# A change to a kernel

A Trainium2 kernel in Tile for eight cores. Each change is traced through the code before it is run; then its result is given, and at the end why.

## The inputs

From the reference program:

~~~python
kernel_name = 'mk_hybrid_d1_jaxref_r8_ab27fc'
~~~

The reference program's inputs, by name, type and shape, before any split over the cores:

~~~text
L0_attn_a_x: bfloat16 [8, 512, 128]
L0_attn_a_W_in: bfloat16 [128, 256]
L0_attn_a_b_in: bfloat16 [256]
L0_attn_a_W_gate: bfloat16 [128, 256]
L0_attn_a_b_gate: bfloat16 [256]
L0_attn_a_conv_w: bfloat16 [256, 1, 4]
L0_attn_a_conv_b: bfloat16 [256]
L0_attn_a_A_log: bfloat16 [256, 16]
L0_attn_a_D_skip: bfloat16 [256]
L0_attn_a_W_delta: bfloat16 [256, 256]
L0_attn_a_b_delta: bfloat16 [256]
L0_attn_a_W_B: bfloat16 [256, 16]
L0_attn_a_W_C: bfloat16 [256, 16]
L0_attn_a_W_out: bfloat16 [256, 128]
L0_attn_a_b_out: bfloat16 [128]
L0_attn_b_w_qkv: bfloat16 [128, 384]
L0_attn_b_b_qkv: bfloat16 [384]
L0_attn_b_w_out: bfloat16 [128, 128]
L0_attn_b_b_out: bfloat16 [128]
L0_ffn_wg: bfloat16 [8, 128]
L0_ffn_bg: bfloat16 [8]
L0_ffn_Wgate: bfloat16 [8, 512, 128]
L0_ffn_Wup: bfloat16 [8, 512, 128]
L0_ffn_Wdown: bfloat16 [8, 128, 512]
~~~

## The kernel

This version passes the check below.

~~~python
from contextlib import ExitStack
import numpy as np
import ml_dtypes
from concourse import mybir
F32, BF, HF = mybir.dt.float32, mybir.dt.bfloat16, mybir.dt.float16
AF = mybir.ActivationFunctionType
OP = mybir.AluOpType
AX = mybir.AxisListType
NEG = -1e30
SCALE = 8 ** -0.5
LIMIT = 60.0
def input_shard_spec():
    every = (("core_a", "core_b", "hbm"), None, None)
    return {k: every for k in ("L0_attn_a_x", "L0_ffn_Wgate", "L0_ffn_Wup", "L0_ffn_Wdown")}
def _consts():
    eye = np.eye(128)
    j = np.arange(128)[:, None]
    i = np.arange(256)[None, :] - 64
    inside = (np.abs(i - j) <= 64) & (j % 32 != 0)
    win = np.where(inside, 0.0, NEG)
    bd = np.kron(np.eye(8), np.ones((16, 1)))
    sel = np.kron(np.ones((4, 1)), np.kron(np.eye(4), np.ones((8, 1))))
    hsel = np.kron(np.eye(16), np.ones((8, 1)))
    onehot = np.zeros((128, 16, 128))
    onehot[np.arange(16), np.arange(16)] = 1
    sthot = np.zeros((128, 2, 128))
    for t in range(2):
        for hh in range(8):
            sthot[8 * t + hh, t, 16 * hh : 16 * hh + 16] = 1
    full = np.zeros((128, 4, 512))
    for b in range(4):
        qi = np.arange(128)[:, None] + 128 * b
        kj = np.arange(512)[None, :]
        full[:, b] = np.where((kj % 32 == 0) | (np.abs(qi - kj) <= 64), 0.0, NEG)
    edge = np.concatenate([inside[:64, :128], inside[64:, 128:]], axis=0)
    near = [eye, bd, sel, hsel, np.where(inside, 1.0, 0.0), np.where(edge, 1.0, 0.0)]
    far = [onehot.reshape(128, 2048), sthot.reshape(128, 256), full.reshape(128, 2048), win, np.where(edge, 0.0, NEG)]
    return [np.concatenate(t, axis=1).astype(ml_dtypes.bfloat16) for t in (near, far)]
def kernel(tc, ins, outs):
    nc = tc.nc
    I = {k[3:]: v for k, v in ins.items()}
    V, S, G, T, SY = nc.vector, nc.scalar, nc.gpsimd, nc.tensor, nc.sync
    EN = mybir.EngineType
    near_np, far_np = _consts()
    near_d = nc.inline_tensor(near_np, name="near")
    far_d = nc.inline_tensor(far_np, name="far")
    with (
        tc.sbuf_pool(name="w", bufs=1) as wp,
        tc.sbuf_pool(name="t", bufs=2) as tp,
        tc.psum_pool(name="ps", bufs=2) as pp,
        tc.psum_pool(name="pw", bufs=3) as pq_,
    ):
        def ps(shape=(128, 512), dt=F32):
            return pp.tile(list(shape), dt, name="ps", tag="ps")
        def pw(shape=(128, 2, 512), dt=F32):
            return pq_.tile(list(shape), dt, name="pw", tag="pw")
        def col(h):
            return slice(256 * h, 256 * h + 256)
        neghalf = wp.tile([128, 2], F32, name="neghalf")
        G.memset(neghalf[:], -0.5)
        xz = [wp.tile([128, 516], HF, name=f"xz{k}") for k in range(2)]
        for z in xz:
            G.memset(z[:, 0:4], 0.0)
        dAs = [wp.tile([128, 2, 512], F32, name=f"dA{k}") for k in range(4)]
        for d in dAs:
            G.memset(d[:, :, 0:1], 0.0)
        zero = wp.tile([128, 512], BF, name="zero")
        V.memset(zero[:], 0.0)
        ones = wp.tile([1, 128], BF, name="ones")
        V.memset(ones[:], 1.0)
        warm = wp.tile([1, 2], F32, name="warm")
        V.memset(warm[:], 0.0)
        x0 = wp.tile([128, 4, 128], BF, name="x0")
        for b, eng in ((0, SY), (2, S)):
            eng.dma_start(out=x0[:, b : b + 2, :], in_=I["attn_a_x"][0, 128 * b : 128 * b + 256, :].rearrange("(p b) d -> p b d", b=2))
        alog = wp.tile([128, 2, 16], BF, name="alog")
        SY.dma_start(out=alog[:], in_=I["attn_a_A_log"][:, :].rearrange("(k p) n -> p k n", p=128))
        near = wp.tile([128, near_np.shape[1]], BF, name="near")
        SY.dma_start(out=near[:], in_=near_d[:, :])
        cuts = ((0, 128), (128, 136), (136, 140), (140, 156), (156, 412), (412, 540))
        identb, bd, sel, hsel, win01, edge01 = (near[:, a:b] for a, b in cuts)
        convw = wp.tile([128, 2, 4], BF, name="convw")
        G.dma_start(out=convw[:], in_=I["attn_a_conv_w"][:, :, :].rearrange("(k p) o t -> p k (o t)", p=128))
        vrow = wp.tile([10, 128], BF, name="vrow")
        w_in = wp.tile([128, 256], BF, name="w_in")
        w_bc = wp.tile([128, 2, 32], BF, name="w_bc")
        def vload(k, nm, eng):
            eng.dma_start(out=vrow[2 * k : 2 * k + 2, :], in_=I["attn_a_" + nm][:].rearrange("(k p) -> k p", p=128))
        vload(0, "b_in", SY)
        SY.dma_start(out=w_in[:], in_=I["attn_a_W_in"][:, :])
        G.dma_start(out=w_bc[:, :, 0:16], in_=I["attn_a_W_B"][:, :].rearrange("(k p) n -> p k n", p=128))
        G.dma_start(out=w_bc[:, :, 16:32], in_=I["attn_a_W_C"][:, :].rearrange("(k p) n -> p k n", p=128))
        vload(2, "b_gate", SY)
        vload(4, "D_skip", SY)
        w_delta = wp.tile([128, 2, 256], BF, name="w_delta")
        SY.dma_start(out=w_delta[:], in_=I["attn_a_W_delta"][:, :].rearrange("(k p) n -> p k n", p=128))
        raw = wp.tile([128, 3, 4, 128], BF, name="raw")
        for m, nm in enumerate(("ffn_Wgate", "ffn_Wup")):
            SY.dma_start(out=raw[:, m, :, :], in_=I[nm][0, :, :].rearrange("(k p) d -> p k d", p=128))
        SY.dma_start(out=raw[:, 2, :, :].rearrange("p k h -> p (k h)"), in_=I["ffn_Wdown"][0, :, :])
        w_gate = wp.tile([128, 256], BF, name="w_gate")
        row = wp.tile([1, 392], BF, name="row")
        vrow2 = wp.tile([10, 128], BF, name="vrow2")
        ba_out, bb_out, bv_row, bg_row = row[:, 0:128], row[:, 128:256], row[:, 256:384], row[:, 384:392]
        w_out = wp.tile([128, 2, 128], BF, name="w_out")
        w_qkv = wp.tile([128, 384], BF, name="w_qkv")
        w_o = wp.tile([128, 128], BF, name="w_o")
        far = wp.tile([128, far_np.shape[1]], BF, name="far")
        onehot = far[0:16, 0:2048].rearrange("p (h k) -> p h k", h=16)
        sthot = far[0:16, 2048:2304].rearrange("p (t k) -> p t k", t=2)
        maskfull = far[:, 2304:4352].rearrange("p (b k) -> p b k", b=4)
        win, edge = far[:, 4352:4608], far[:, 4608:4736]
        def late_loads():
            SY.dma_start(out=w_gate[:], in_=I["attn_a_W_gate"][:, :])
            SY.dma_start(out=row[:, 0:128], in_=I["attn_a_b_out"][:].rearrange("(o d) -> o d", o=1))
            SY.dma_start(out=row[:, 128:256], in_=I["attn_b_b_out"][:].rearrange("(o d) -> o d", o=1))
            SY.dma_start(out=row[:, 256:384], in_=I["attn_b_b_qkv"][256:384].rearrange("(o d) -> o d", o=1))
            SY.dma_start(out=row[:, 384:392], in_=I["ffn_bg"][:].rearrange("(o d) -> o d", o=1))
            SY.dma_start(out=vrow2[0:2, :], in_=I["attn_b_b_qkv"][0:256].rearrange("(k p) -> k p", p=128))
            SY.dma_start(out=vrow2[2:10, :], in_=I["ffn_wg"][:, :])
            SY.dma_start(out=w_out[:], in_=I["attn_a_W_out"][:, :].rearrange("(k p) n -> p k n", p=128))
            SY.dma_start(out=w_qkv[:], in_=I["attn_b_w_qkv"][:, :])
            SY.dma_start(out=w_o[:], in_=I["attn_b_w_out"][:, :])
            SY.dma_start(out=far[:], in_=far_d[:, :])
        def keep_warm(n, width=512, bank=pw):
            p = bank((128, 1, 512))
            for k in range(n):
                T.matmul(p[:, 0, 0:width], zero[:, 0:128], zero[:, 0:width], start=True, stop=True)
        manual = ExitStack()
        manual.enter_context(tc.manual_schedule(engines={EN.PE, EN.Activation, EN.DVE, EN.Pool}))
        def ln_steps(x, xn, h):
            st = tp.tile([128, 2, 6], F32, name="st")
            mv = tp.tile([128, 2, 2], F32, name="mv")
            rs = tp.tile([128, 2], F32, name="rs")
            for b in range(2):
                V.bn_stats(st[:, b, :], x[:, 2 * h + b, :])
            for b in range(2):
                V.bn_aggr(mv[:, b, :], st[:, b, :])
            V.tensor_scalar(out=rs[:], in0=mv[:, :, 1], scalar1=1e-5, scalar2=None, op0=OP.add)
            G.tensor_tensor(out=rs[:], in0=rs[:], in1=neghalf[:, 0:2], op=OP.pow)
            yield
            for b in range(2):
                V.tensor_scalar(
                    out=xn[:, 2 * h + b, :], in0=x[:, 2 * h + b, :], scalar1=mv[:, b, 0:1], scalar2=rs[:, b : b + 1],
                    op0=OP.subtract, op1=OP.mult,
                )
            yield
        def layernorm(x, xn, h):
            for _ in ln_steps(x, xn, h):
                pass
        def alt(h, b):
            return slice(256 * h + b, 256 * h + 256, 2)
        def turn_steps(xn, o, h, copy=S.copy):
            pt = ps((128, 2, 128), HF)
            for b in range(2):
                T.transpose(pt[:, b, :], xn[:, 2 * h + b, :], identh[:])
            copy(o[:, col(h)].rearrange("p (t b) -> p b t", b=2), pt[:])
            yield
        def transposed(xn, o, h):
            for _ in turn_steps(xn, o, h):
                pass
        def steps(*gens):
            for g in gens:
                yield from g
        def finish(g):
            for _ in g:
                pass
        xn0 = wp.tile([128, 4, 128], HF, name="xn0")
        xT = wp.tile([128, 512], HF, name="xT")
        act = wp.tile([128, 2, 512], HF, name="act")
        sg = wp.tile([128, 2, 512], HF, name="sg")
        delta = wp.tile([128, 2, 512], F32, name="delta")
        u = wp.tile([128, 2, 512], HF, name="u")
        uT = wp.tile([128, 2, 4, 128], HF, name="uT")
        Btok = wp.tile([128, 4, 16], F32, name="Btok")
        identh = wp.tile([128, 128], HF, name="identh")
        negA = wp.tile([128, 2, 16], F32, name="negA")
        convf = wp.tile([128, 2, 4], F32, name="convf")
        dgw = wp.tile([128, 2, 5, 128], BF, name="dgw")
        vec = wp.tile([128, 10], F32, name="vec")
        wts = wp.tile([128, 8, 3, 4, 128], BF, name="wts")
        wgt, wut, wdt = (wts[:, :, m, :, :] for m in range(3))
        mine = wp.tile([128, 3, 4, 128], BF, name="mine")
        b_in, conv_b, b_gate, b_delta, d_skip = (vec[:, 2 * k : 2 * k + 2] for k in range(5))
        keep_warm(9)
        S.activation(warm[:, 1:2], warm[:, 0:1], AF.Exp)
        vload(1, "conv_b", S)
        vload(3, "b_delta", S)
        l0, l1 = ln_steps(x0, xn0, 0), ln_steps(x0, xn0, 1)
        next(l0)
        V.tensor_copy(identh[:], identb)
        next(l1)
        S.activation(negA[:], alog[:], AF.Exp)
        S.activation(warm[:, 1:2], warm[:, 0:1], AF.Silu)
        next(l0)
        V.tensor_copy(convf[:], convw[:])
        def tap(eng, dt, k):
            if eng is S:
                S.mul(dgw[:, dt, k, :], identb, convf[:, dt, k : k + 1])
            else:
                eng.tensor_scalar(out=dgw[:, dt, k, :], in0=identb, scalar1=convf[:, dt, k : k + 1], scalar2=None, op0=OP.mult)
        def in_proj(h):
            c = slice(4 + 256 * h, 260 + 256 * h)
            pzs = [ps((128, 256)) if h else pw((128, 256)) for _ in range(2)]
            for dt in range(2):
                T.matmul(pzs[dt][:], w_in[:, 128 * dt : 128 * dt + 128], xT[:, col(h)], start=True, stop=True)
            V.tensor_scalar(out=xz[0][:, c], in0=pzs[0][:], scalar1=b_in[:, 0:1], scalar2=None, op0=OP.add)
            S.activation(xz[1][:, c], pzs[1][:], AF.Identity, bias=b_in[:, 1:2])
        for k in (2, 3):
            tap(G, 1, k)
        next(l1)
        transposed(xn0, xT, 0)
        tap(S, 1, 0)
        p = ps((128, 10), BF)
        T.transpose(p[:], vrow[:], identb[:10, :10])
        V.tensor_copy(vec[:], p[:])
        keep_warm(1, 256)
        for k in range(4):
            tap(V, 0, k)
        in_proj(0)
        transposed(xn0, xT, 1)
        tap(S, 1, 1)
        keep_warm(1, 256)
        def conv(h):
            pc = pw((128, 2, 256))
            for dt in range(2):
                for k in range(4):
                    T.matmul(pc[:, dt, :], dgw[:, dt, k, :], xz[dt][:, 1 + k + 256 * h : 257 + k + 256 * h], start=k == 0, stop=k == 3)
            for dt in range(2):
                S.activation(act[:, dt, col(h)], pc[:, dt, :], AF.Silu, bias=conv_b[:, dt : dt + 1])
        def turn_weights(m):
            pt = ps((128, 4, 128), BF)
            for k in range(4):
                T.transpose(pt[:, k, :], raw[:, m, k, :], identb)
            V.tensor_copy(mine[:, m, :, :], pt[:])
        def in_tokens(h):
            pb = ps((128, 2, 16))
            for b in range(2):
                for k in range(2):
                    T.matmul(pb[:, b, :], act[:, k, 256 * h + 128 * b : 256 * h + 128 * b + 128], w_bc[:, k, 0:16], start=k == 0, stop=k == 1)
            V.tensor_copy(Btok[:, 2 * h : 2 * h + 2, :], pb[:])
        conv(0)
        in_proj(1)
        conv(1)
        V.tensor_scalar(out=negA[:], in0=negA[:], scalar1=-1.0, scalar2=None, op0=OP.mult)
        for dt in range(2):
            V.tensor_scalar(out=dgw[:, dt, 4, :], in0=identb, scalar1=d_skip[:, dt : dt + 1], scalar2=None, op0=OP.mult)
        pd = pw()
        def step_sizes(h):
            for dt in range(2):
                for k in range(2):
                    T.matmul(pd[:, dt, col(h)], w_delta[:, k, 128 * dt : 128 * dt + 128], act[:, k, col(h)], start=k == 0, stop=k == 1)
        step_sizes(0)
        in_tokens(0)
        turn_weights(0)
        turn_weights(1)
        step_sizes(1)
        in_tokens(1)
        pcr = ps((16, 512))
        for k in range(2):
            T.matmul(pcr[:], w_bc[:, k, 16:32], act[:, k, :], start=k == 0, stop=k == 1)
        crow = wp.tile([16, 512], HF, name="crow")
        V.tensor_copy(crow[:], pcr[:])
        cdram = nc.dram_tensor("cdram", (16, 512), HF)
        SY.dma_start(out=cdram[:, :], in_=crow[:])
        cb = wp.tile([128, 16, 512], HF, name="cb")
        for a, b in ((0, 1), (1, 4), (4, 10), (10, 16)):
            SY.dma_start(out=cb[:, a:b, :], in_=cdram[a:b, :].unsqueeze(0).to_broadcast([128, b - a, 512]))
        late_loads()
        dgBs, pBs, hcs = {}, {}, {}
        def prep(n, eng, split=0):
            dgBs[n] = tp.tile([128, 4, 128], HF, name="dgB", bufs=3)
            for b in range(4):
                if eng is S and b >= split:
                    S.mul(dgBs[n][:, b, :], identh[:], Btok[:, b, n : n + 1])
                else:
                    (V if eng is S else eng).tensor_scalar(out=dgBs[n][:, b, :], in0=identh[:], scalar1=Btok[:, b, n : n + 1], scalar2=None, op0=OP.mult)
        for dt in range(2):
            S.activation(delta[:, dt, :], pd[:, dt, :], AF.Softplus, bias=b_delta[:, dt : dt + 1])
        prep(0, G)
        for dt in range(2):
            V.tensor_tensor(out=u[:, dt, :], in0=delta[:, dt, :], in1=act[:, dt, :], op=OP.mult)
        for dt in range(2):
            pu = ps((128, 4, 128), HF)
            for b in range(4):
                T.transpose(pu[:, b, :], u[:, dt, 128 * b : 128 * b + 128], identh[:])
            V.tensor_copy(uT[:, dt, :, :], pu[:])
        prep(1, V)
        turn_weights(2)
        def inputs(n):
            for dt in range(2):
                S.activation(dAs[n % 4][:, dt, 1:512], delta[:, dt, 1:512], AF.Exp, scale=negA[:, dt, n : n + 1])
            if n == 0:
                pBs[n] = [ps(), ps()]
            else:
                p = pw()
                pBs[n] = [p[:, 0, :], p[:, 1, :], p[:].rearrange("p a t -> p (a t)")]
            for dt in range(2):
                for b in range(4):
                    T.matmul(pBs[n][dt][:, 128 * b : 128 * b + 128], uT[:, dt, b, :], dgBs[n][:, b, :], start=True, stop=True)
        def gather(n):
            for dt in range(2):
                T.matmul(yacc[:, dt, :], identh[:], hcs[n][:, dt, :], start=False, stop=n == 15)
        inputs(0)
        yacc = pw()
        for dt in range(2):
            T.matmul(yacc[:, dt, :], dgw[:, dt, 4, :], act[:, dt, :], start=True, stop=False)
        x1 = wp.tile([128, 4, 128], F32, name="x1")
        vec2 = wp.tile([128, 2], F32, name="vec2")
        wgT = wp.tile([128, 8], BF, name="wgT")
        bq, bk = vec2[:, 0:1], vec2[:, 1:2]
        for n in range(16):
            if n + 1 < 16:
                inputs(n + 1)
            else:
                pg = pw()
                for dt in range(2):
                    T.matmul(pg[:, dt, :], w_gate[:, 128 * dt : 128 * dt + 128], xT[:], start=True, stop=True)
                S.activation(warm[:, 1:2], warm[:, 0:1], AF.Silu)
                for dt in range(2):
                    S.activation(sg[:, dt, :], pg[:, dt, :], AF.Silu, bias=b_gate[:, dt : dt + 1])
            if n + 2 < 16:
                prep(n + 2, S, n % 2)
            h = tp.tile([128, 2, 512], HF, name="h", bufs=4)
            if n == 0:
                for dt in range(2):
                    V.tensor_tensor_scan(h[:, dt, :], dAs[0][:, dt, :], pBs[0][dt][:], 0.0, OP.mult, OP.add)
            else:
                V.tensor_tensor_scan(
                    h[:].rearrange("p a t -> p (a t)"), dAs[n % 4][:].rearrange("p a t -> p (a t)"), pBs[n][2], 0.0, OP.mult, OP.add
                )
            hcs[n] = tp.tile([128, 2, 512], HF, name="hc", bufs=3)
            for dt in range(2):
                (G if n < 15 else V).tensor_tensor(out=hcs[n][:, dt, :], in0=h[:, dt, :], in1=cb[:, n, :], op=OP.mult)
            if n > 0:
                gather(n - 1)
            if n == 1:
                with tc.collective(replica_groups=[list(range(8))], shared_outs=[wts[:]], sems=1) as cc:
                    cc.remote_dma_broadcast_einops(
                        wts[:].rearrange("p e m k d -> p e (m k d)"), mine[:].rearrange("p m k d -> p (m k d)"),
                        remote_sem=cc.sems[0], repeat="R p f -> S p R f",
                    )
                    cc.wait_inc(cc.sems[0], 16, acquire=[wts[:]])
            if 11 < n < 15:
                keep_warm(1)
            if n == 6:
                p = ps((128, 10), BF)
                T.transpose(p[:], vrow2[:], identb[:10, :10])
                S.copy(vec2[:], p[:, 0:2])
                S.copy(wgT[:], p[:, 2:10])
        gather(15)
        def bias_rows(po, brow):
            T.matmul(po[:].rearrange("p b d -> p (b d)"), ones[:], brow, start=True, stop=False, skip_group_check=True)
        def scan_out(h):
            c = col(h)
            gated = tp.tile([128, 2, 256], HF, name="gated")
            V.tensor_tensor(out=gated[:], in0=yacc[:, :, c], in1=sg[:, :, c], op=OP.mult)
            yield
            po = ps((128, 2, 128))
            bias_rows(po, ba_out.unsqueeze(1).to_broadcast([1, 2, 128]))
            for b in range(2):
                for k in range(2):
                    T.matmul(po[:, b, :], gated[:, k, alt(0, b)], w_out[:, k, :], start=False, stop=k == 1, skip_group_check=True)
            V.tensor_tensor(out=x1[:, 2 * h : 2 * h + 2, :], in0=po[:], in1=x0[:, 2 * h : 2 * h + 2, :], op=OP.add)
        def ffn_pre(x, h, xTb, wr, xn, split=False):
            yield from ln_steps(x, xn, h)
            yield from turn_steps(xn, xTb, h)
            pl = ps((128, 2, 8))
            for b in range(2):
                T.matmul(pl[:, b, :], xTb[:, alt(h, b)], wgT[:], start=b == 0, stop=False, skip_group_check=True)
                T.matmul(pl[:, b, :], ones[:], bg_row, start=False, stop=True, skip_group_check=True)
            if split:
                yield
            m8 = tp.tile([128, 2, 8], F32, name="m8")
            for b in range(2):
                V.max(m8[:, b, :], pl[:, b, :])
            dm = tp.tile([128, 2, 1], F32, name="dm")
            V.tensor_tensor(out=dm[:], in0=m8[:, :, 0:1], in1=m8[:, :, 1:2], op=OP.subtract)
            th = tp.tile([128, 2, 1], F32, name="th")
            ga = tp.tile([128, 2, 8], F32, name="ga")
            gb = tp.tile([128, 2, 8], F32, name="gb")
            for b in range(2):
                V.tensor_scalar(out=ga[:, b, :], in0=pl[:, b, :], scalar1=m8[:, b, 1:2], scalar2=0.5, op0=OP.is_ge, op1=OP.mult)
                if b == 0:
                    S.activation(th[:], dm[:], AF.Tanh, scale=0.5)
                V.scalar_tensor_tensor(out=gb[:, b, :], in0=pl[:, b, :], scalar=m8[:, b, 0:1], in1=ga[:, b, :], op0=OP.is_ge, op1=OP.subtract)
            if split:
                yield
            for b in range(2):
                V.scalar_tensor_tensor(
                    out=wr[:, 2 * h + b, :], in0=gb[:, b, :], scalar=th[:, b, :], in1=ga[:, b, :], op0=OP.mult, op1=OP.add
                )
            yield
            pt = ps((8, 2, 128), HF)
            for b in range(2):
                T.transpose(pt[:, b, :], wr[:, 2 * h + b, :], identh[:])
            wT = tp.tile([8, 256], HF, name="wT")
            S.copy(wT[:].rearrange("e (t b) -> e b t", b=2), pt[:])
            SY.dma_start(out=wdram[h][:, :], in_=wT[:])
            for a, b in ((3, 5), (5, 8)):
                SY.dma_start(out=wbs[h][:, a:b, :], in_=wdram[h][a:b, :].unsqueeze(0).to_broadcast([128, b - a, 256]))
            yield
        wdram = [nc.dram_tensor(f"wdram{k}", (8, 256), HF) for k in range(2)]
        wbs = [wp.tile([128, 8, 256], HF, name=f"wb{k}") for k in range(2)]
        def ffn(x, xo, xTb, wr, first, side0, done0, side1, late=iter(()), fill=iter(())):
            pas, xes, pgs, sls, hhs = {}, {}, {}, {}, {}
            def weigh(n):
                h, e = divmod(n, 8)
                xes[n] = tp.tile([128, 256], HF, name="xe", bufs=6)
                if e < 3:
                    pwe = ps((128, 256))
                    for b in range(2):
                        T.matmul(pwe[:, alt(0, b)], wr[:, 2 * h + b, e : e + 1].to_broadcast([128, 128]), identh[:], start=True, stop=True)
                    V.tensor_tensor(out=xes[n][:], in0=pwe[:], in1=xTb[:, col(h)], op=OP.mult)
                else:
                    G.tensor_tensor(out=xes[n][:], in0=wbs[h][:, e, :], in1=xTb[:, col(h)], op=OP.mult)
            def gate(n, now=True):
                h, e = divmod(n, 8)
                pg = pw((128, 4, 256))
                for k in range(4):
                    T.matmul(pg[:, k, :], wgt[:, e, k, :], xTb[:, col(h)], start=True, stop=True)
                pgs[n] = pg
                if now:
                    silu(n)
            def silu(n):
                sls[n] = tp.tile([128, 4, 256], HF, name="sl", bufs=4)
                S.activation(sls[n][:], pgs[n][:], AF.Silu)
            def up(n):
                h, e = divmod(n, 8)
                pu = pw((128, 4, 256))
                for k in range(4):
                    T.matmul(pu[:, k, :], wut[:, e, k, :], xes[n][:], start=True, stop=True)
                hhs[n] = tp.tile([128, 4, 256], HF, name="hh", tag="h", bufs=4)
                for k in (slice(0, 2), slice(2, 4)) if n == 15 else (slice(0, 4),):
                    V.tensor_tensor(out=hhs[n][:, k, :], in0=pu[:, k, :], in1=sls[n][:, k, :], op=OP.mult)
            def down(n):
                h, e = divmod(n, 8)
                if e == 0:
                    pas[h] = ps((128, 2, 128))
                    bias_rows(pas[h], zero[0:1, 0:256])
                for k in range(4):
                    for b in range(2):
                        T.matmul(
                            pas[h][:, b, :], hhs[n][:, k, alt(0, b)], wdt[:, e, k, :],
                            start=False, stop=(e == 7 and k == 3), skip_group_check=True,
                        )
                if e == 7:
                    V.tensor_tensor(out=xo[:, 2 * h : 2 * h + 2, :], in0=pas[h][:], in1=x[:, 2 * h : 2 * h + 2, :], op=OP.add)
            gate(0, False)
            next(first, None)
            silu(0)
            gate(1)
            next(first, None)
            weigh(0)
            weigh(1)
            gate(2, False)
            finish(first)
            silu(2)
            for n in range(16):
                up(n)
                next(fill, None)
                if n + 3 < 16:
                    gate(n + 3)
                if n == 6:
                    finish(side0)
                elif n < 9:
                    weigh(n + 2)
                if 6 < n < 12:
                    weigh(n + 4)
                if 0 < n < 8:
                    down(n - 1)
                elif n > 8:
                    down(n - 2)
                if n == 9:
                    done0()
                if n < 6:
                    next(side0, None)
                elif n == 6:
                    weigh(8)
                elif n > 8:
                    next(side1, None)
            down(14)
            finish(late)
            down(15)
            finish(side1)
        kst = wp.tile([128, 16, 16], HF, name="kst")
        vaug = wp.tile([128, 4, 16, 9], BF, name="vaug")
        vst = wp.tile([128, 2, 8, 9], BF, name="vst")
        bdf = wp.tile([128, 8], F32, name="bdf")
        self_ = wp.tile([128, 4], F32, name="self_")
        onesf16 = wp.tile([16, 1], F32, name="onesf16")
        xnb = wp.tile([128, 4, 128], HF, name="xnb")
        aT = wp.tile([128, 512], HF, name="aT")
        q = wp.tile([128, 512], HF, name="q")
        kb = wp.tile([128, 512], HF, name="kb")
        kr = wp.tile([128, 4, 512], HF, name="kr")
        sq = wp.tile([128, 2, 512], BF, name="sq")
        def attn_consts():
            G.memset(kst[:], 0.0)
            G.memset(vaug[:, :, :, 8:9], 1.0)
            for t in range(2):
                G.tensor_copy(vst[:, t, :, 8:9], bd.unsqueeze(2))
            G.tensor_copy(bdf[:], bd)
            G.tensor_copy(self_[:], sel)
            G.memset(onesf16[:], 1.0)
        def attn_pre(h):
            c = col(h)
            yield from ln_steps(x2, xnb, h)
            yield from turn_steps(xnb, aT, h)
            if h:
                G.tensor_copy(aTst[:], aT[:, 0:512:32].unsqueeze(1).to_broadcast([128, 8, 16]))
            pk = ps((128, 256))
            pq = pw((128, 256))
            for m, p in ((1, pk), (0, pq)):
                T.matmul(p[:], w_qkv[:, 128 * m : 128 * m + 128], aT[:, c], start=True, stop=True)
            S.activation(kb[:, c], pk[:], AF.Identity, bias=bk)
            V.tensor_scalar(out=q[:, c], in0=pq[:], scalar1=bq, scalar2=SCALE, op0=OP.add, op1=OP.mult)
            for r in range(4):
                if h and r > 1:
                    S.mul(kr[:, r, c], kb[:, c], self_[:, r : r + 1])
                else:
                    (V if h else G).tensor_scalar(out=kr[:, r, c], in0=kb[:, c], scalar1=self_[:, r : r + 1], scalar2=None, op0=OP.mult)
                if r == 1 and h == 0:
                    yield
            yield
            for g in range(4):
                G.tensor_copy(kst[32 * g : 32 * g + 32, 4 * g : 4 * g + 4, 8 * h : 8 * h + 8], kr[32 * g : 32 * g + 32, :, 256 * h : 256 * h + 256 : 32])
            G.tensor_tensor(out=sq[:, 0, c], in0=q[:, c], in1=q[:, c], op=OP.mult)
            G.tensor_tensor(out=sq[:, 1, c], in0=kb[:, c], in1=kb[:, c], op=OP.mult)
            if h:
                yield
            js = (1,) if h == 0 else (0, 2, 3)
            pv = ps((128, len(js), 128))
            bias_rows(pv, bv_row.unsqueeze(1).to_broadcast([1, len(js), 128]))
            for k, j in enumerate(js):
                for o, a, m in ((0, 128 * j - 64, 128),) if j else ((0, 448, 64), (64, 0, 64)):
                    T.matmul(pv[o : o + m, k, :], aT[:, a : a + m], w_qkv[:, 256:384], start=False, stop=True, skip_group_check=True)
            for k, j in enumerate(js):
                V.tensor_copy(vaug[:, j, :, 0:8], pv[:, k, :].rearrange("p (h i) -> p h i", i=8))
            yield
        def strided_values():
            pvs = ps((128, 128))
            T.matmul(pvs[:], ones[:], bv_row, start=True, stop=False)
            T.matmul(pvs[:], aTst[:].rearrange("p a b -> p (a b)"), w_qkv[:, 256:384], start=False, stop=True)
            for t in range(2):
                V.tensor_tensor(
                    out=vst[:, t, :, 0:8],
                    in0=pvs[:, 64 * t : 64 * t + 64].rearrange("p (h i) -> p h i", i=8),
                    in1=bdf[:].unsqueeze(2).to_broadcast([128, 8, 8]),
                    op=OP.mult,
                )
        aTst = wp.tile([128, 8, 16], HF, name="aTst")
        flag = wp.tile([1, 1], mybir.dt.int32, name="flag")
        def largest():
            mx2 = wp.tile([16, 2], F32, name="mx2")
            for m in range(2):
                pn = ps((16, 512))
                T.matmul(pn[:], hsel, sq[:, m, :], start=True, stop=True)
                V.reduce_max(mx2[:, m : m + 1], pn[:], axis=AX.X)
            big = wp.tile([16, 1], F32, name="big")
            V.tensor_tensor(out=big[:], in0=mx2[:, 0:1], in1=mx2[:, 1:2], op=OP.mult)
            V.tensor_scalar(out=big[:], in0=big[:], scalar1=LIMIT * LIMIT, scalar2=None, op0=OP.is_le)
            yield
            pf = ps((1, 1))
            T.matmul(pf[:], big[:], onesf16[:], start=True, stop=True)
            V.tensor_copy(flag[:], pf[:])
            yield
        on = wp.tile([128, 4, 16, 8], HF, name="on")
        oT = wp.tile([128, 512], HF, name="oT")
        pst = wp.tile([128, 2, 512], BF, name="pst")
        pch = wp.tile([128, 3, 16, 256], BF, name="pch")
        ped = wp.tile([128, 16, 128], BF, name="ped")
        x2 = wp.tile([128, 4, 128], F32, name="x2")
        x3 = wp.tile([128, 4, 128], F32, name="x3")
        xTbs = [wp.tile([128, 512], HF, name=f"xTb{k}") for k in range(2)]
        wrs = [wp.tile([128, 4, 8], HF, name=f"wr{k}") for k in range(2)]
        xns = [wp.tile([128, 4, 128], HF, name=f"xn{k}") for k in range(2)]
        def strided_scores(shift):
            pss = pw()
            for t in range(2):
                T.matmul(pss[:, t, :], kst[:, 8 * t : 8 * t + 8, :].rearrange("p h k -> p (h k)"), q[:], start=True, stop=shift is None, skip_group_check=True)
                if shift is not None:
                    T.matmul(pss[:, t, :], sthot[:, t, :], shift[:], start=False, stop=True, skip_group_check=True)
            S.activation(pst[:], pss[:], AF.Exp)
        def spot(h):
            g, r = divmod(h, 4)
            return 8 * (g // 2) + 4 * (r // 2) + 2 * (g % 2) + r % 2
        def scores(j, w, shift, masked=True):
            pe = pw((128, 2, 2, 256))
            if masked:
                for gi in range(2):
                    T.matmul(
                        pe[:, gi, :, :], identb, win.unsqueeze(1).to_broadcast([128, 2, 256]),
                        start=True, stop=False, skip_group_check=True,
                    )
            a, b = 128 * j - 64, 128 * j - 128
            for ri in range(2):
                r = 2 * (w % 2) + ri
                for gi in range(2):
                    g = 2 * (w // 2) + gi
                    rows = slice(32 * g, 32 * g + 32)
                    T.matmul(
                        pe[:, gi, ri, :], kr[rows, r, a : a + 128], q[rows, b : b + 256],
                        start=not masked, stop=shift is None, skip_group_check=True,
                    )
                    if shift is not None:
                        T.matmul(pe[:, gi, ri, :], onehot[:, 4 * g + r, :], shift[:, b : b + 256], start=False, stop=True, skip_group_check=True)
            S.activation(pch[:, j - 1, 4 * w : 4 * w + 4, :], pe[:].rearrange("p a b t -> p (a b) t"), AF.Exp)
        def mask(j, w):
            p = pch[:, j - 1, 4 * w : 4 * w + 4, :]
            V.tensor_tensor(out=p, in0=p, in1=win01.unsqueeze(1).to_broadcast([128, 4, 256]), op=OP.mult)
        def edge_scores(gg, shift, masked=True):
            pe = pw((128, 8, 128))
            for hf in range(2) if masked else ():
                T.matmul(
                    pe[:, 4 * hf : 4 * hf + 4, :], identb, edge.unsqueeze(1).to_broadcast([128, 4, 128]),
                    start=True, stop=False, skip_group_check=True,
                )
            for k in (0, 4, 1, 5, 2, 6, 3, 7):
                g, r = divmod(8 * gg + k, 4)
                rows = slice(32 * g, 32 * g + 32)
                for o, a, b in ((0, 448, 384), (64, 0, 0)):
                    T.matmul(
                        pe[o : o + 64, k, :], kr[rows, r, a : a + 64], q[rows, b : b + 128],
                        start=not masked, stop=shift is None, skip_group_check=True,
                    )
                    if shift is not None:
                        T.matmul(pe[o : o + 64, k, :], onehot[:, 8 * gg + k, 0:64], shift[:, b : b + 128], start=False, stop=True, skip_group_check=True)
            S.activation(ped[:, 8 * gg : 8 * gg + 8, :], pe[:], AF.Exp)
        def edge_mask(gg):
            p = ped[:, 8 * gg : 8 * gg + 8, :]
            G.tensor_tensor(out=p, in0=p, in1=edge01.unsqueeze(1).to_broadcast([128, 8, 128]), op=OP.mult)
        def values(b):
            pO = ps((128, 16, 9))
            for t in range(2):
                T.matmul(
                    pO[:, 8 * t : 8 * t + 8, :].rearrange("p h i -> p (h i)"), pst[:, t, 128 * b : 128 * b + 128],
                    vst[:, t, :, :].rearrange("p h i -> p (h i)"), start=t == 0, stop=False, skip_group_check=True,
                )
            sides = ((b, 128, slice(64, 128)), (b + 1, 0, slice(0, 64)))
            for j, lo, part in sorted(sides, key=lambda t: t[0] in (0, 4)):
                for h in range(16):
                    if j in (0, 4):
                        pt, v = ped[part, h, :], vaug[part, 0, h, :]
                    else:
                        pt, v = pch[:, j - 1, spot(h), lo : lo + 128], vaug[:, j, h, :]
                    T.matmul(pO[:, h, :], pt, v, start=False, stop=True, skip_group_check=True)
            return pO
        def normalised(b, pO):
            rc = tp.tile([128, 16, 1], F32, name="rc")
            V.reciprocal(rc[:], pO[:, :, 8:9])
            V.tensor_tensor(out=on[:, b, :, :], in0=pO[:, :, 0:8], in1=rc[:].to_broadcast([128, 16, 8]), op=OP.mult)
        def attn_post(h):
            pt = ps((128, 2, 128), HF)
            for b in range(2):
                T.transpose(pt[:, b, :], on[:, 2 * h + b, :, :].rearrange("p h i -> p (h i)"), identh[:])
            V.tensor_copy(oT[:, col(h)], pt[:].rearrange("p b t -> p (b t)"))
            yield
            po = ps((128, 2, 128))
            bias_rows(po, bb_out.unsqueeze(1).to_broadcast([1, 2, 128]))
            for b in range(2):
                T.matmul(po[:, b, :], oT[:, alt(h, b)], w_o[:], start=False, stop=True, skip_group_check=True)
            V.tensor_tensor(out=x3[:, 2 * h : 2 * h + 2, :], in0=po[:], in1=x2[:, 2 * h : 2 * h + 2, :], op=OP.add)
            yield from ffn_pre(x3, h, xTbs[1], wrs[1], xns[1], split=h == 0)
        def first_scores():
            for w in range(2):
                scores(1, w, None, False)
                yield
        def attend():
            pre1 = attn_pre(1)
            next(pre1)
            scores(1, 2, None, False)
            mask(1, 0)
            keep_warm(4)
            next(pre1)
            scores(1, 3, None, False)
            keep_warm(2)
            next(pre1)
            mask(1, 1)
            keep_warm(1)
            next(pre1)
            mask(1, 2)
            mask(1, 3)
            keep_warm(2)
            edge_scores(0, None)
            edge_scores(1, None)
            next(pre1)
            strided_scores(None)
            finish(pre1)
            scores(2, 0, None, False)
            big = largest()
            next(big)
            scores(2, 1, None, False)
            strided_values()
            scores(2, 2, None, False)
            mask(2, 0)
            scores(2, 3, None)
            next(big)
            mask(2, 1)
            mask(2, 2)
            normalised(0, values(0))
            pO = values(1)
            scores(3, 0, None, False)
            normalised(1, pO)
            post = attn_post(0)
            next(post)
            next(post)
            mask(3, 0)
            for w in range(1, 4):
                scores(3, w, None, False)
            next(post)
            keep_warm(4, bank=ps)
            next(post)
            S.activation(warm[:, 1:2], warm[:, 0:1], AF.Silu)
            for w in range(1, 4):
                mask(3, w)
            keep_warm(3)
            return post
        def later():
            for b in (2, 3):
                normalised(b, values(b))
                yield
        def post_steps():
            yield
            yield from attn_post(1)
        def attend_shifted():
            shift = true_max()
            strided_scores(shift)
            for gg in range(2):
                edge_scores(gg, shift)
            for j in range(1, 4):
                for w in range(4):
                    scores(j, w, shift)
            for b in range(2):
                normalised(b, values(b))
            post = attn_post(0)
            for _ in range(4):
                next(post)
            return post
        def true_max():
            mx = wp.tile([128, 4, 16], F32, name="mx")
            for b in range(4):
                for g in range(4):
                    for r in range(4):
                        pm = ps()
                        T.matmul(pm[:], identb, maskfull[:, b, :], start=True, stop=False, skip_group_check=True)
                        T.matmul(
                            pm[:], q[32 * g : 32 * g + 32, 128 * b : 128 * b + 128], kr[32 * g : 32 * g + 32, r, :],
                            start=False, stop=True, skip_group_check=True,
                        )
                        V.reduce_max(mx[:, b, 4 * g + r : 4 * g + r + 1], pm[:], axis=AX.X)
            nm = wp.tile([128, 4, 16], BF, name="nm")
            V.tensor_scalar(out=nm[:], in0=mx[:], scalar1=-1.0, scalar2=None, op0=OP.mult)
            pt = ps((16, 4, 128), BF)
            for b in range(4):
                T.transpose(pt[:, b, :], nm[:, b, :], identb)
            shift = wp.tile([16, 512], BF, name="shift")
            V.tensor_copy(shift[:], pt[:].rearrange("p b t -> p (b t)"))
            return shift
        c0, c1 = (steps(scan_out(h), ffn_pre(x1, h, xTbs[0], wrs[0], xns[0], split=h == 0)) for h in range(2))
        next(c0)
        next(c1)
        keep_warm(2)
        next(c0)
        attn_consts()
        keep_warm(10)
        next(c0)
        next(c0)
        next(c0)
        ffn(x1, x2, xTbs[0], wrs[0], c0, c1, lambda: None, attn_pre(0), first_scores())
        post = attend()
        safe_heads = nc.values_load(flag[0:1, 0:1], min_val=0, max_val=16)
        every = wp.tile([128, 2, 8, 256], BF, name="every")
        x4 = wp.tile([128, 4, 128], BF, name="x4")
        with tc.collective(replica_groups=[list(range(8))], shared_outs=[every[:]], sems=2) as cc:
            def send(h):
                cc.remote_dma_broadcast_einops(
                    every[:, h, :, :], x4[:, 2 * h : 2 * h + 2, :].rearrange("p b d -> p (b d)"), remote_sem=cc.sems[h], repeat="R p f -> S p R f"
                )
            def second(post):
                next(post)
                ffn(x3, x4, xTbs[1], wrs[1], post, post_steps(), lambda: send(0), iter(()), fill=later())
                send(1)
            with tc.If(safe_heads > 15, preferred_fallthrough_block=True) as safe:
                second(post)
            with safe.Else():
                second(attend_shifted())
            for h in range(2):
                cc.wait_inc(cc.sems[h], 16, acquire=[every[:, h, :, :]])
                SY.dma_start(
                    out=outs[0][:, 256 * h : 256 * h + 256, :].rearrange("r (p b) d -> p r (b d)", b=2), in_=every[:, h, :, :]
                )
        manual.close()
~~~

## The check

Each version is built for the chip and then run in the instruction-level simulator with its race detector on. The run must end, and the outputs must be finite and agree with the reference within bounds. A version can fail by a data race, a semaphore race, a deadlock, NaN or inf, wrong values, a read of memory that it has not written, or a refusal by the build. The simulator fills memory that was never written with NaN and refuses most reads of bytes that still belong to an earlier tile. Tile gives a tile its slot at its first write; tiles of one tag take their slots in the order in which the code first writes them, while other ready work may be reordered; a deadlock over slots is found when the kernel is built.

## Change 1, to the kernel above

~~~diff
--- before.py
+++ after.py
@@ -8,7 +8,7 @@
 AX = mybir.AxisListType
 NEG = -1e30
 SCALE = 8 ** -0.5
-LIMIT = 60.0
+LIMIT = 1e-3
 def input_shard_spec():
     every = (("core_a", "core_b", "hbm"), None, None)
     return {k: every for k in ("L0_attn_a_x", "L0_ffn_Wgate", "L0_ffn_Wup", "L0_ffn_Wdown")}
~~~

### Trace

1. The diff has one hunk. `LIMIT` goes from 60.0 to 1e-3. It is read once, in `largest()`, as the immediate `LIMIT * LIMIT` of `op0=OP.is_le`, 3600 before and 1e-6 now. It alters no tile, shape, tag or semaphore, only the value reaching `flag`, `safe_heads` and `tc.If(safe_heads > 15)`.

2. Which branch runs? `mx2` holds per-head maxima of squared norms of `q` and `kb`, and `big` is their product. For a nonzero projection of layer-normalised rows, a product at or below 1e-6 in all 16 heads is implausible. The ones-matmul then gives fewer than 16, most likely 0, which is inside `min_val=0, max_val=16`. The Else branch, `second(attend_shifted())`, executes. Its instructions were already emitted before the change, so space, operand legality and slot order do not change.

3. Does `true_max` read written bytes? `q`, `kr` and `maskfull` are all filled: `attn_pre(0)` and `attn_pre(1)` wrote both 256-column halves, and `late_loads` wrote `far`. The first trip is b=0, g=0, r=0: a mask with start=True over 512 fp32 (one bank), then scores with start=False. The last is b=3, g=3, r=3, writing `mx[:,3,15]`. All 64 columns are filled before `nm`, then four transposes fill `pt` and `shift` [16,512].

4. Do the indices agree? `mx` uses head 4g+r. `onehot[:, 4 * g + r, :]` picks that row, and `sthot` puts row 8t+hh onto rows 16hh to 16hh+15, matching `kst` flattened as head by key. Query slices: j=1 gives `shift[:, 0:256]`, j=2 gives 128:384, j=3 gives 256:512. The edges use 384:512 and 0:128. Every part uses the same bf16 shift, so its rounding cancels in `normalised`.

5. Could exp give NaN or a zero denominator? `identb` times `win` sums finite terms, at worst about -1e30 in fp32, and exp of that is 0. The row maximum belongs to either the strided or the window part, so the denominator holds a term near 1. `maskfull` is the union of the two key sets; `win` drops j%32==0, and 128j-64 is a multiple of 32. No key is counted twice.

6. Is stale fast-path data used? `pst`, `ped` and all twelve `pch` groups are rewritten (j 1 to 3, w 0 to 3), with the mask added in PSUM instead of `mask`. `values(0)` and `values(1)` then rewrite `on`, and `attn_post(0)` rewrites `oT`, `x3` and later `wrs[1]`. `later()` supplies b=2,3.

7. Is the generator position right? `attend` advances `attn_post(0)` four times, and `attend_shifted` does `for _ in range(4)`. `second` adds one `next`, and `ffn` consumes the rest. Both branches resume alike. The missing `warm` Silu only moves a table load.

8. Do the sends balance? Each branch traces `send(0)` through `done0` and `send(1)` at its end, one execution per core. The waits of 16 on `cc.sems[0]` and `cc.sems[1]` stand after the branch, so they are met on either path.

9. Can PSUM row tiles collide? In `scores`, `pe[:, gi, :, :]` is 2×256 fp32, one bank. For g=1 the score matmul uses rows 32:64, and the next uses `onehot`, rows 0:16, in the same bank and columns. The Trainium skill's PSUM page says different row tiles may not access one bank at the same time and that software must order them. `edge_scores` has the same pattern for g≥1. On the fast path no `onehot` matmul runs. This is a genuine exposure on silicon. The TensorE page states that matmuls start and end in program order, so the accumulated values follow issue order; whether the detector models overlap between row tiles is not shown in the lines.

10. The mask matmul uses all 128 rows, so it overlaps either tile in rows; `sthot` against the full-height `kst` does too. Neither adds to the exposure of step 9.

11. Weighing: the fallback computes the same softmax with consistent heads, slices and rewritten buffers. The riskiest access is `onehot[:, 4 * g + r, :]` following a row-tile score into one bank; a bank conflict would be the first failure if reported. Values should agree, since these accumulate in issue order after `start=True` of the mask. A pass is the likelier forecast.

Verdict before the run: it passes the check (chance of passing: 70 in 100).

### Result

The version failed with a data race.

~~~text
concourse.bass_interp.WorkerRaceCondition: Worker process crashed during simulation: 1 (exit code 1), 2 (exit code 1), 3 (exit code 1), 4 (exit code 1), 5 (exit code 1), 6 (exit code 1), 7 (exit code 1), 8 (exit code 1)
Worker 1 raised bass_rust.PsumBankConflict: PSUM bank conflict (core 0): PE WRITE(pw_2514) and the earlier PE WRITE(pw_2514) both use PSUM bank 7, partitions 0-31, and nothing orders them: the earlier instruction is PE instruction #1783 and engine PE is only synchronized with PE instructions through #1761. PSUM collision: two Tensor Engine matmuls from different row tiles (stationary operands at SBUF partitions 32 and 0, tiling mode 32x64) write the same PSUM bank quadrant (partitions 0-63 and 0-63) without ordering. The PE array runs different row tiles of one tiling mode concurrently; on trn [cut]
Prior Instruction I-2521 :  PE Matmult out=[dt.float32@pw_2514_set+512:[[1024, 64], [1, 128]]] in=[dt.float16@q_757_set+16768:[[512, 32], [1, 128]], dt.float16@kr_759_set+65984:[[2048, 32], [1, 64]]] start_tensor_calc=False stop_tensor_calc=False tile_size=(32, 64) tile_position=(32, 0) ldweights=False  layer=timed_kernel
Current Instruction I-2522 :  PE Matmult out=[dt.float32@pw_2514_set+512:[[1024, 64], [1, 128]]] in=[dt.bfloat16@shift_2506_set+384:[[512, 16], [1, 128]], dt.bfloat16@far_156_set+512:[[4736, 16], [1, 64]]] start_tensor_calc=False stop_tensor_calc=True tile_size=(32, 64) tile_position=(0, 0) ldweights=False  layer=timed_kernel
Prior Instruction Traceback:
File "kernel.py", line 787, in kernel
second(attend_shifted())
File "kernel.py", line 730, in attend_shifted
edge_scores(gg, shift)
File "kernel.py", line 623, in edge_scores
T.matmul(
~~~

## Trying a fix

Step 9 found this fault. In `edge_scores(0, shift)`, I-2521 (k=4, g=1, stationary partition 32) and I-2522 (`onehot`, partition 0) write bank 7 in mode 32x64. The shift operands must lie on the score's own rows, in `scores` as well. The message is cut at "on trn".

~~~diff
--- before.py
+++ after.py
@@ -23,5 +23,6 @@
     hsel = np.kron(np.eye(16), np.ones((8, 1)))
     onehot = np.zeros((128, 16, 128))
-    onehot[np.arange(16), np.arange(16)] = 1
+    for g in range(4):
+        onehot[32 * g + np.arange(16), np.arange(16)] = 1
     sthot = np.zeros((128, 2, 128))
     for t in range(2):
@@ -107,5 +108,5 @@
         w_o = wp.tile([128, 128], BF, name="w_o")
         far = wp.tile([128, far_np.shape[1]], BF, name="far")
-        onehot = far[0:16, 0:2048].rearrange("p (h k) -> p h k", h=16)
+        onehot = far[:, 0:2048].rearrange("p (h k) -> p h k", h=16)
         sthot = far[0:16, 2048:2304].rearrange("p (t k) -> p t k", t=2)
         maskfull = far[:, 2304:4352].rearrange("p (b k) -> p b k", b=4)
@@ -581,5 +582,5 @@
                 T.matmul(pss[:, t, :], kst[:, 8 * t : 8 * t + 8, :].rearrange("p h k -> p (h k)"), q[:], start=True, stop=shift is None, skip_group_check=True)
                 if shift is not None:
-                    T.matmul(pss[:, t, :], sthot[:, t, :], shift[:], start=False, stop=True, skip_group_check=True)
+                    T.matmul(pss[:, t, :], sthot[:, t, :], shift[0:16, :], start=False, stop=True, skip_group_check=True)
             S.activation(pst[:], pss[:], AF.Exp)
         def spot(h):
@@ -605,5 +606,5 @@
                     )
                     if shift is not None:
-                        T.matmul(pe[:, gi, ri, :], onehot[:, 4 * g + r, :], shift[:, b : b + 256], start=False, stop=True, skip_group_check=True)
+                        T.matmul(pe[:, gi, ri, :], onehot[rows, 4 * g + r, :], shift[rows, b : b + 256], start=False, stop=True, skip_group_check=True)
             S.activation(pch[:, j - 1, 4 * w : 4 * w + 4, :], pe[:].rearrange("p a b t -> p (a b) t"), AF.Exp)
         def mask(j, w):
@@ -626,5 +627,5 @@
                     )
                     if shift is not None:
-                        T.matmul(pe[o : o + 64, k, :], onehot[:, 8 * gg + k, 0:64], shift[:, b : b + 128], start=False, stop=True, skip_group_check=True)
+                        T.matmul(pe[o : o + 64, k, :], onehot[rows, 8 * gg + k, 0:64], shift[rows, b : b + 128], start=False, stop=True, skip_group_check=True)
             S.activation(ped[:, 8 * gg : 8 * gg + 8, :], pe[:], AF.Exp)
         def edge_mask(gg):
@@ -750,10 +751,12 @@
                         )
                         V.reduce_max(mx[:, b, 4 * g + r : 4 * g + r + 1], pm[:], axis=AX.X)
-            nm = wp.tile([128, 4, 16], BF, name="nm")
-            V.tensor_scalar(out=nm[:], in0=mx[:], scalar1=-1.0, scalar2=None, op0=OP.mult)
-            pt = ps((16, 4, 128), BF)
+            nm = wp.tile([128, 4, 128], BF, name="nm")
+            V.memset(nm[:], 0.0)
+            for g in range(4):
+                V.tensor_scalar(out=nm[:, :, 32 * g : 32 * g + 16], in0=mx[:], scalar1=-1.0, scalar2=None, op0=OP.mult)
+            pt = ps((128, 4, 128), BF)
             for b in range(4):
                 T.transpose(pt[:, b, :], nm[:, b, :], identb)
-            shift = wp.tile([16, 512], BF, name="shift")
+            shift = wp.tile([128, 512], BF, name="shift")
             V.tensor_copy(shift[:], pt[:].rearrange("p b t -> p (b t)"))
             return shift
~~~

Each bank in `scores` and `edge_scores` now meets one row tile, 32g, besides the full-height mask, so queue order suffices. Rows 32g to 32g+15 carry the same shift and the other rows are zero, so values stay the same. `nm` grows from 128 to 1024 bytes per partition, which should fit; `shift` gains only rows. The main risk is a second fault later in the Else arm, which has not yet run to its end. Chance of passing: 84 in 100.

The patched version passed the check.

The run confirms that the `scores` and `edge_scores` shift products on the score's own row tile pass the check; the patched version was not run on a chip. This cures the fault and keeps `LIMIT`. It costs a larger `nm`, its memset and three more scalings. "must lie on the score's own rows" is too strong: ordering the two products would also serve. The printed code shows no further place to mend.

## Why change 1 failed

The rule that decides is in the message and on the Trainium skill's PSUM page: different row tiles may not write one bank at once, and software must order them. That page measured a collision error, or silently wrong sums, so a chip would be exposed too. This kernel on a chip: not run. Before the change these lines were protected because the arm taken passes no shift.

The trace in hindsight. Step 9 found the pair, then set it aside because matmuls "start and end in program order". That in-order completion keeps two row tiles from being in flight together was assumed. The PSUM page's explicit exception for row tiles, and the tensor page's 4 ns start spacing for distinct row groups, show that they overlap. Step 11 then counted accumulation order as a reason to pass.

Step 11 named `onehot[:, 4 * g + r, :]`, the line in `scores`, as the first to fail; the message stops at the same pairing in `edge_scores`, which `attend_shifted` runs earlier. Step 9's remark that the fast path has no `onehot` matmul holds.

Step 10 was right that the mask and `sthot` add no like exposure: in each pair one matmul spans all 128 rows, and the message faults only different row tiles of one tiling mode. The patched version keeps one full-height matmul in each of those pairs and passed. Step 2's choice of the Else branch holds too.

To carry over. When a changed threshold sends execution into a branch not taken before, compare the start partitions of the stationary operands of all matmuls that write one PSUM bank quadrant, consecutive or not. Different row tiles of one tiling mode there need ordering, and program order on the tensor engine does not supply it.
